# A change to a kernel

A Trainium2 kernel in raw Bass. Each change is traced through the code before it is run; then its result is given, and at the end why.

## The inputs

The reference program's inputs, by name, type and shape:

~~~text
x: float32 [4, 512, 256]
ctx_1024: float32 [4, 512, 256]
mask_BxS2_bf1: bool [4, 512]
g_xattn: float32 [1]
g_ffn: float32 [1]
L0_xattn_W_q: float32 [256, 256]
L0_xattn_b_q: float32 [256]
L0_xattn_W_k: float32 [256, 256]
L0_xattn_b_k: float32 [256]
L0_xattn_W_v: float32 [256, 256]
L0_xattn_b_v: float32 [256]
L0_xattn_W_o: float32 [256, 256]
L0_xattn_b_o: float32 [256]
L0_ffn_gate_w: float32 [16, 256]
L0_ffn_w1: float32 [16, 256, 1024]
L0_ffn_w2: float32 [16, 1024, 256]
~~~

## The kernel

This version passes the check below. Parts that the changes do not touch are left out, as marked.

~~~python
from contextlib import ExitStack
import concourse.bass as bass
from concourse import mybir
F32 = mybir.dt.float32
BF16 = mybir.dt.bfloat16
U32 = mybir.dt.uint32
ALU = mybir.AluOpType
ACT = mybir.ActivationFunctionType
AX = mybir.AxisListType
P = 128
WINDOW = 64
HEADS = 16
EPS = 1e-5
MASKED = 1e30
DROPPED = 8192.0
# ... lines 16 to 19 left out
def flamingo_kernel(nc, x, ctx_in, mask, g_xattn, g_ffn, W_q, b_q, W_k, b_k, W_v, b_v, W_o, b_o,
                    gate_w, w1, w2, out):
    B, S, D = x.shape
    E, _, F = w1.shape
    T = S // P
    KD = D // P
# ... lines 26 to 30 left out
    CAP = capacity(B * S, E)
    SR = CAP // 2
    REST = CAP - P
    ROW = 2 * D + 2
    UNITS = 2 * KD * 4
    CHUNKS = UNITS // 4
# ... lines 37 to 41 left out
    with es:
        def sb(name, shape, dt=F32):
            return es.enter_context(nc.sbuf_tensor(name, shape, dt))
        def sem(name):
            return es.enter_context(nc.semaphore(name))
        ident = sb("ident", [P, P])
        idle_rows = sb("idle_rows", [P, 512], BF16)
        head_mask = sb("head_mask", [P, HG])
        parity_mask = sb("parity_mask", [P, 2])
        causal = sb("causal", [P, 2 * WINDOW], BF16)
        before = sb("before", [P, P], BF16)
        ones = sb("ones", [P, P], BF16)
        countdown = sb("countdown", [P, T, E])
        token_no = sb("token_no", [P, B * T])
# ... lines 56 to 59 left out
        tanh_g = sb("tanh_g", [P, 2])
# ... lines 61 to 67 left out
        key_valid = sb("key_valid", [P, WINDOW + S], BF16)
        mask_next = [sb(f"mask_next{i}", [P, 2, NW // 2, 2 * WINDOW], BF16) for i in range(2)]
        mask_now = sb("mask_now", [P, 2, NW // 2, 2 * WINDOW], BF16)
# ... lines 71 to 76 stand in the diff
        xn = sb("xn", [P, T, D])
        stats = sb("stats", [P, B, T, 6])
# ... lines 79 to 94 left out
        attT = sb("attT", [P, KD, S])
        rows = [sb(f"rows{i}", [P, T, ROW]) for i in range(2)]
# ... lines 97 to 99 left out
        rstd2 = sb("rstd2", [P, 2, T])
        x1nT = sb("x1nT", [P, KD, S])
        top = sb("top", [P, T])
        lowered = sb("lowered", [P, T, E])
        exps = sb("exps", [P, T, E])
        marks = sb("marks", [P, T, E])
        best = sb("best", [P, T])
        onehot = sb("onehot", [P, T, E], BF16)
        seen = sb("seen", [P, E], BF16)
# ... lines 109 to 115 stand in the diff
        rank = sb("rank", [P, T])
        past = sb("past", [P, T])
        slot_f = sb("slot_f", [P, T])
        slot = [sb(f"slot{i}", [P, T], U32) for i in range(2)]
# ... lines 120 to 127 left out
        bank = [es.enter_context(nc.psum_tensor(f"bank{i}", [P, 512], F32)) for i in range(8)]
        ps_scores, ps_probsT, ps_wide, ps_misc = bank[0:4], bank[4:6], bank[6], bank[7]
        project_home, x1nT_home = (ps_misc, ps_wide), (ps_wide, ps_misc)
        route_home, count_home = ps_wide, ps_wide
# ... lines 132 to 136 left out
        w_in = [sem(f"w_in_{w}") for w in "qkvog"]
        v_shifted = [sem("v_shifted_early"), sem("v_shifted_late")]
        prefilled, x1_out = sem("prefilled"), [sem(f"x1_out{i}") for i in range(2)]
        scattered = [sem(f"scattered{i}") for i in range(2)]
# ... lines 141 to 146 left out
        const_step, consts_ready, empty_ready = sem("const_step"), sem("consts_ready"), sem("empty_ready")
# ... lines 148 to 159 left out
        scores_ready, scores_taken = sem("scores_ready"), sem("scores_taken")
        exp_done, r_total_ready, probs_ready = sem("exp_done"), sem("r_total_ready"), sem("probs_ready")
        probsT_ready = sem("probsT_ready")
        probsT_taken = [sem("probsT_taken_dve"), sem("probsT_taken_act")]
        att_ready, att_even, att_taken = sem("att_ready"), sem("att_even"), sem("att_taken")
        o_ready, x1_ready = sem("o_ready"), sem("x1_ready")
        x1_stat, x1_meanvar, x1_eps, x1_rstd = sem("x1_stat"), sem("x1_meanvar"), sem("x1_eps"), sem("x1_rstd")
        x1n_ready = sem("x1n_ready")
# ... lines 168 to 176 stand in the diff
        y_taken, rest_taken = sem("y_taken"), [sem(f"rest_taken{j}") for j in range(4)]
        def value(n, per, k):
            return n * per + k
        def window(n, i):
            half, g, wi = i // 8, i // 4 % 2, i % 4
            if n == LAST and half == 1:
                return wi // 2, 4 + 2 * g + wi % 2
            return g, half * 4 + wi
        M_BANKS = [range(0, 3), range(3, 6), range(6, 8)]
# ... lines 186 to 219 stand in the diff
            def load_ctx(n):
                if n > 0:
                    sp.wait_ge(ctxT_ready, value(n - 1, 2, 2))
                sp.dma_start(ctx_rows[:], ctx_in[n].rearrange("(t p) d -> p t d", p=P)).then_inc(ctx_in_s, 16)
            def shift_v(n, m):
                sp.wait_ge(v_taken, value(n, 2, m + 1))
                first, t0, t1 = max(2 * m, 1), 2 * m, 2 * m + 2
                sp.dma_start(v_shift[WINDOW:P, t0:t1, :], v[0:WINDOW, t0:t1, :]).then_inc(v_shifted[m], 16)
                sp.dma_start(v_shift[0:WINDOW, first:t1, :], v[WINDOW:P, first - 1:t1 - 1, :]).then_inc(v_shifted[m], 16)
            def store_x1(n):
                sp.wait_ge(x1_ready, value(n, 2, 2 if n < LAST else 3))
                sp.dma_start(out[n].rearrange("(t p) d -> p t d", p=P), rows[n % 2][:, :, D:2 * D]).then_inc(x1_out[n % 2], 16)
# ... lines 232 to 325 left out
        def _(pool):
# ... lines 327 to 377 left out
            def mask_of(n):
# ... lines 379 to 386 left out
                for e in range(2):
                    keys = key_valid[:, e * WINDOW:e * WINDOW + S].rearrange("p (w k) -> p w k", k=2 * WINDOW)
                    pool.tensor_tensor(mask_next[n % 2][:, e], keys,
                                       causal[:].unsqueeze(1).to_broadcast([P, NW // 2, 2 * WINDOW]),
                                       ALU.mult).then_inc(mask_ready, 1)
            def base_of(n):
# ... lines 393 to 396 left out
                pool.tensor_tensor(x_all[:, n], x_all[:, n], bias_og[:].unsqueeze(1).to_broadcast([P, T, D]),
                                   ALU.add).then_inc(x_based, 1)
            def norm(n, i):
                if not 0 <= n < B:
                    return
                pool.wait_ge(r_total_ready, value(n, UNITS, i + 1))
                pool.tensor_tensor(probs[:, i % NP_], probs[:, i % NP_],
                                   r_total[:, i % NP_].unsqueeze(2).to_broadcast([P, PAIRS, 2 * WINDOW]),
                                   ALU.mult).then_inc(probs_ready, 1)
# ... lines 406 to 416 stand in the diff
                pool.indirect_dma_start(out=queue, out_offset=bass.IndirectOffsetOnAxis(ap=slot[n % 2][:, t:t + 1], axis=0),
                                        in_=rows[n % 2][:, t, :], in_offset=None, bounds_check=E * CAP - 1,
                                        oob_is_err=False).then_inc(scattered[n % 2], 16)
# ... lines 420 to 504 left out
        def _(act):
# ... lines 506 to 527 left out
            def take_ctxT(n, k, ps):
# ... lines 529 to 532 left out
                act.activation(ctxT[:, k], ps[:], ACT.Copy).then_inc(ctxT_taken, 1)
            def take_k(n, g, ps):
# ... lines 535 to 537 left out
                if n > 0:
                    act.wait_ge(scores_ready, value(n - 1, CHUNKS, 3 + g))
                act.activation(kT[:, g, WINDOW:], ps[:], ACT.Identity,
                               bias=bias_qk_raw[:, 1, g:g + 1]).then_inc(k_taken, 1)
            def exp(n, i):
                if not 0 <= n < B:
                    return
                act.wait_ge(scores_taken, value(n, UNITS, i + 1))
                for j in range(PAIRS):
# ... lines 547 to 553 stand in the diff
                if i >= NT:
                    act.wait_ge(att_ready, value(n, CHUNKS, (i - NT) // 4 + 1))
# ... lines 556 to 562 stand in the diff
                act.wait_ge(x1nT_ready, value(n, 2, m + 1))
                ts = part(n, m)
# ... lines 565 to 576 stand in the diff
                    act.activation(gateT[:], ps[:, 0:KD * E].rearrange("p (k e) -> p k e", e=E), ACT.Copy
                                   ).then_inc(wT_taken[4], 1)
                take_x1nT(n, 1)
            take_wT(0, 1, bank[4])
# ... lines 581 to 589 left out
            act.activation(tanh_g[:], gates[:], ACT.Tanh).then_inc(tanh_ready, 1)
# ... lines 591 to 647 left out
            take_probsT(LAST, 7)
            exp(LAST, 12)
            exp(LAST, 13)
            exp(LAST, 14)
# ... lines 652 to 665 stand in the diff
                    if not first:
                        act.wait_ge(rest_ready, e - 1)
                        act.wait_ge(y_ready, e - 1)
                    n = len(ms) * CAP
# ... lines 670 to 677 left out
        def _(dve):
# ... lines 679 to 719 left out
            def low_of(n, i):
                if not 0 <= n < B:
                    return
                _, w = window(n, i)
# ... lines 724 to 733 left out
                last.then_inc(scores_taken, 1)
            def r_total_of(n, i):
                if not 0 <= n < B:
                    return
                dve.wait_ge(exp_done, value(n, UNITS, i + 1))
                dve.reciprocal(r_total[:, i % NP_], total[:, i % NP_]).then_inc(r_total_ready, 1)
            def take_probsT(n, i):
                if not 0 <= n < B:
                    return
                dve.wait_ge(probsT_ready, value(n, UNITS, i + 1))
                if i >= NT:
                    dve.wait_ge(att_ready, value(n, CHUNKS, (i - NT) // 4 + 1))
                elif n > 0:
# ... lines 747 to 768 stand in the diff
            def x1_of(n, k):
                if not 0 <= n < B:
                    return
                dve.wait_ge(o_ready, value(n, 2, k + 1))
                dve.wait_ge(x_based, n + 1)
                if n > 1:
                    dve.wait_ge(x1_out[n % 2], 16 * (n // 2))
                    dve.wait_ge(scattered[n % 2], 16 * T * (n // 2))
                ts = part(n, k)
                dve.scalar_tensor_tensor(rows[n % 2][:, ts[0]:ts[-1] + 1, D:2 * D],
                                         o_bank(n, k)[:, 0:len(ts) * D].rearrange("p (t d) -> p t d", d=D), tanh_g[:, 0:1],
                                         x_all[:, n, ts[0]:ts[-1] + 1], ALU.mult, ALU.add).then_inc(x1_ready, 1)
            def x1_stats(n, m):
                if not 0 <= n < B:
                    return
                dve.wait_ge(x1_ready, value(n, 2, m + 1))
                for t in part(n, m):
                    last = dve.bn_stats(stats2[:, n % 2, t], rows[n % 2][:, t, D:2 * D])
                last.then_inc(x1_stat, 1)
                dve.wait_ge(x1_stat, value(n, 2, m + 1))
                dve.sem_inc(dve_waited, 1)
                for t in part(n, m):
                    last = dve.bn_aggr(mean_var2[:, n % 2, t], stats2[:, n % 2, t])
                last.then_inc(x1_meanvar, 1)
            def x1_norm(n, m):
                if not 0 <= n < B:
                    return
                dve.wait_ge(x1_rstd, value(n, 2, m + 1))
                for t in part(n, m):
# ... lines 798 to 882 stand in the diff
                    dve.tensor_copy(wT[:, 3], ps[:].rearrange("p (k d) -> p k d", k=KD)).then_inc(wT_taken[3], 1)
                    return
                x1_of(n, 1)
                x1_stats(n, 1)
# ... lines 887 to 891 left out
            for k in range(KD):
                dve.wait_ge(ctxT_ready, k + 1)
                dve.tensor_copy(ctxT[:, k], bank[k][:]).then_inc(ctxT_taken, 1)
            dve.wait_ge(parity_ready, 1)
            dve.tensor_scalar(scale_q[:], parity_mask[:], -float(HD) ** -0.5, None, ALU.mult).then_inc(scale_ready, 1)
            dve.wait_ge(bias_in, 2 * 16)
            for e in range(2):
                dve.tensor_scalar(bias_q[:, e], bias_qk_raw[:, 0], parity_mask[:, e:e + 1], -float(HD) ** -0.5,
                                  ALU.mult, ALU.mult).then_inc(scale_ready, 1)
# ... lines 901 to 909 left out
            dve.tensor_scalar(bias_og[:], bias_o[:], tanh_g[:, 0:1], None, ALU.mult).then_inc(bias_ready, 2)
            x_stats(2)
            for b in range(LAST):
# ... lines 913 to 922 left out
                take_att(b - 1, 3)
                take_v(b, 0, ps_misc)
                r_total_of(b, 4)
                take_probsT(b, 0)
# ... lines 927 to 932 stand in the diff
                low_of(b, 9)
                r_total_of(b, 7)
                low_of(b, 10)
                take_v(b, 1, ps_misc)
# ... lines 937 to 1011 left out
            choose(LAST - 1)
            r_total_of(LAST, 14)
            take_probsT(LAST, 10)
# ... lines 1015 to 1042 stand in the diff
                    dve.wait_ge(hidden_ready, 3 * e - 3)
                dve.tensor_copy(xdT[i % 2][:], ps_xdT[i % 2][:, 0:KD * CAP].rearrange("p (k c) -> p k c", c=CAP)
                                ).then_inc(xdT_taken, 1)
            def take_place(turn, i):
                dve.wait_ge(base_in[i], 32 * turn + 32)
                dve.tensor_copy(place[i][0:REST, 1:2], base[i][0:REST, 1, D + 1:D + 2])
                dve.tensor_copy(place[i][:, 0:1], base[i][:, 0, D + 1:D + 2]).then_inc(place_ready, 1)
            def add_rest(e, i, j):
# ... lines 1051 to 1053 left out
                dve.scalar_tensor_tensor(rest[:, 0:D], ps_rest[i % 2][j * REST:(j + 1) * REST, 0:D], rest[:, D:D + 1],
                                         rest[:, 0:D], ALU.mult, ALU.add).then_inc(rest_taken[j], 1)
            def take_rest(e, i):
                dve.wait_ge(rest_ready, e + 1)
                for j in range(4):
                    add_rest(e, i, j)
            def take_y(e, i):
                dve.wait_ge(y_ready, e + 1)
                dve.scalar_tensor_tensor(base[i][:, 0, 0:D], ps_y[:, 0:D], base[i][:, 0, D:D + 1], base[i][:, 0, 0:D],
                                         ALU.mult, ALU.add).then_inc(y_taken, 1)
# ... lines 1064 to 1078 stand in the diff
            for i in (0, 2):
                pair(0, i, True, False)
            with dve.Fori(1, E // NQ - 1) as turn:
# ... lines 1082 to 1086 left out
        def _(pe):
            def keep_warm(ps, times):
                for _ in range(times):
                    pe.matmul(ps[:], idle_rows[:, 0:P], idle_rows[:], start=True, stop=True)
            def wT_of(i, ps):
                pe.wait_ge(w_in[i], 16)
                for k in range(KD):
                    for d in range(KD):
                        last = pe.transpose(ps[:, k * D + d * P:k * D + (d + 1) * P],
# ... lines 1096 to 1102 stand in the diff
            def xnT_of(n, k, ps):
                if not 0 <= n < B:
# ... lines 1105 to 1164 left out
            def probsT_of(n, i):
                if not 0 <= n < B:
                    return
                pe.wait_ge(probs_ready, value(n, UNITS, i + 1))
                if i >= 2 or n > 0:
                    pe.wait_ge(probsT_taken[i % 2], value(n, UNITS // 2, i // 2))
                for j in range(PAIRS):
                    last = pe.transpose(ps_probsT[i % 2][:, j * P:(j + 1) * P], probs[:, i % NP_, j], ident[:])
                last.then_inc(probsT_ready, 1)
            def attend(n, c):
                if not 0 <= n < B:
                    return
                half = c // 2
                for copied in probsT_taken:
# ... lines 1179 to 1185 stand in the diff
                for wi in range(4):
                    i = 4 * c + wi
# ... lines 1188 to 1194 stand in the diff
            def project(n, m):
                if not 0 <= n < B:
                    return
                ts = part(n, m)
                pe.wait_ge(att_taken, value(n, CHUNKS, CHUNKS // 2 * (m + 1) if n < LAST else m + 2))
                if n == 0 and m == 0:
                    pe.wait_ge(wT_taken[3], 1)
                for t in ts:
                    for g in range(KD):
                        last = pe.matmul(o_bank(n, m)[:, (t - ts[0]) * D:(t - ts[0] + 1) * D], attT[:, g, t * P:(t + 1) * P],
                                         wT[:, 3, g], start=(g == 0), stop=(g == KD - 1))
                last.then_inc(o_ready, 1)
# ... lines 1207 to 1248 stand in the diff
                pe.wait_ge(probsT_taken[0], B * UNITS // 2)
                for k in range(KD):
                    for s in range(2):
                        pe.matmul(ps_xdT[0][:, k * CAP + s * SR:k * CAP + (s + 1) * SR], q_rows[0][:, s, k * P:(k + 1) * P],
                                  ident[0:SR, 0:SR], start=(k == 0 and s == 0), stop=False, skip_group_check=True)
            def dispatch(n, ts):
                for t in ts:
                    pe.wait_ge(at_slot_ready[n % 2], t + 1)
                    for k in range(KD):
                        last = pe.matmul(ps_xdT[0][:, k * CAP:(k + 1) * CAP], rows[n % 2][:, t, k * P:(k + 1) * P],
                                         at_slot[n % 2][:, t], start=False, stop=(n == LAST and t == T - 1),
                                         skip_group_check=True)
                if n == LAST and ts[-1] == T - 1:
                    last.then_inc(xdT_ready, 1)
# ... lines 1263 to 1291 left out
            for b in range(LAST):
                first = b == 0
# ... lines 1294 to 1395 left out
            pe.wait_ge(x1_ready, value(LAST - 1, 2, 2))
# ... lines 1397 to 1399 left out
            pe.wait_ge(att_taken, value(LAST, CHUNKS, 1))
# ... lines 1401 to 1403 left out
            pe.wait_ge(x1nT_taken, value(LAST - 1, 2, 2))
# ... lines 1405 to 1407 left out
            route(LAST - 1)
            probsT_of(LAST, 10)
            pe.wait_ge(att_taken, value(LAST, CHUNKS, 2))
# ... lines 1411 to 1450 stand in the diff
                if not first:
                    pe.wait_ge(xdT_taken, e - 1)
# ... lines 1453 to 1482 left out
            def rest_product(turn, i, first):
                e = NQ * turn + i
                pe.wait_ge(w2_in[i % 2], loaded(turn, i))
                pe.wait_ge(gelu_done, 3 * e + 3)
                if not first:
                    pe.wait_ge(rest_taken[3], e - 1)
                for step in range(KF // 4):
                    for j in range(4):
                        k = KF // 4 * j + step
                        last = pe.matmul(ps_rest[i % 2][j * REST:(j + 1) * REST, 0:D], hidden[i % 2][:, k, P:CAP],
                                         w2_sb[i % 2][:, k], start=(step == 0), stop=(step == KF // 4 - 1))
                last.then_inc(rest_ready, 1)
# ... lines 1495 to 1514 stand in the diff
            with pe.Fori(1, E // NQ - 1) as turn:
                for i in (0, 2):
# ... lines 1517 to 1543 left out
~~~

## The check

Each version is built for the chip and then run in the instruction-level simulator with its race detector on. The run must end, and the outputs must be finite and agree with the reference within bounds. A version can fail by a data race, a semaphore race, a deadlock, NaN or inf, wrong values, a read of memory that it has not written, or a refusal by the build. The simulator fills memory that was never written with NaN and refuses most reads of bytes that still belong to an earlier tile.

## Change 1, to the kernel above

~~~diff
--- before.py
+++ after.py
@@ -71,6 +71,8 @@
         w_raw = sb("w_raw", [P, 4, KD, D])
         gate_raw = sb("gate_raw", [E, D])
         wT = sb("wT", [P, 4, KD, D])
+        gate_stats = sb("gate_stats", [E, 6])
+        gate_mean = sb("gate_mean", [E, 2])
         gateT = sb("gateT", [P, KD, E])
         x_all = sb("x_all", [P, B, T, D])
         ctx_rows = sb("ctx_rows", [P, T, D])
@@ -109,7 +111,6 @@
         seen_add = sb("seen_add", [P, E])
         expsum = sb("expsum", [P, T])
         r_expsum = sb("r_expsum", [P, T])
-        slot_no = [sb(f"slot_no{i}", [P, T]) for i in range(2)]
         slot_iota = sb("slot_iota", [P, CAP])
         at_slot = [sb(f"at_slot{i}", [P, T, CAP]) for i in range(2)]
         ranks = sb("ranks", [P, T, E])
@@ -168,9 +169,10 @@
         x1nT_ready, x1nT_taken = sem("x1nT_ready"), sem("x1nT_taken")
         logits_ready, logits_taken, exps_ready = sem("logits_ready"), sem("logits_taken"), sem("exps_ready")
         router_step, onehot_ready, weights_ready = sem("router_step"), sem("onehot_ready"), sem("weights_ready")
-        last_step = sem("last_step")
         counts_ready, counts_taken, slots_ready = sem("counts_ready"), sem("counts_taken"), sem("slots_ready")
-        slot_no_ready, at_slot_ready = sem("slot_no_ready"), [sem(f"at_slot_ready{i}") for i in range(2)]
+        at_slot_ready = [sem(f"at_slot_ready{i}") for i in range(2)]
+        gate_stat, gate_meaned, gate_centred = sem("gate_stat"), sem("gate_meaned"), sem("gate_centred")
+        last_recip, last_weights_ready = sem("last_recip"), sem("last_weights_ready")
         xdT_ready, xdT_taken, place_ready = sem("xdT_ready"), sem("xdT_taken"), sem("place_ready")
         hidden_ready, gelu_done = sem("hidden_ready"), sem("gelu_done")
         rest_ready, y_ready = sem("rest_ready"), sem("y_ready")
@@ -186,34 +188,39 @@
         T_LAG = 3
         RANK_STEPS = 5
         LAST = B - 1
+        def att_bank(n, c):
+            return {2: bank[0], 3: bank[1]}.get(c, ps_wide) if n == LAST else ps_wide
         def o_bank(n, m):
             if n == LAST:
-                return (ps_wide, ps_misc, ps_scores[0])[m]
+                return (ps_wide, ps_wide, bank[5])[m]
             if n == LAST - 1:
                 return (ps_misc, ps_wide)[m]
             return project_home[m]
         def x1nT_bank(n, m):
             if n == LAST:
-                return (ps_misc, ps_misc, ps_scores[1])[m]
+                return (bank[2], bank[0], bank[1])[m]
             if n == LAST - 1:
                 return (ps_wide, ps_wide)[m]
             return x1nT_home[m]
-        def logits_bank(n, m):
+        def logits_bank(n):
             if n == LAST:
-                return (ps_misc, ps_scores[2])[m]
+                return bank[3]
             return ps_misc if n == LAST - 1 else route_home
-        def counts_bank(n, m):
-            if n == LAST:
-                return (ps_wide, ps_scores[3])[m]
-            return ps_misc if n == LAST - 1 else count_home
-        def tiles(n, m):
-            return (range(0, T - 1), range(T - 1, T))[m] if n == LAST else range(T)
+        def counts_bank(n):
+            return ps_misc if n >= LAST - 1 else count_home
         def part(n, k):
             return (range(0, 2), range(2, 3), range(3, 4))[k] if n == LAST else range(2 * k, 2 * k + 2)
+        def att_views(n, c):
+            half, g = c // 2, c % 2
+            if n == LAST and half == 1:
+                src = att_bank(n, c)[:].rearrange("p (g w e q) -> p g w e q", g=2, w=2, e=2)
+                dst = attT[:, :, c * P:(c + 1) * P].rearrange("p g (w q) -> p g w q", q=WINDOW)
+                return dst, src[:, :, :, 0], src[:, :, :, 1]
+            src = att_bank(n, c)[:].rearrange("p (w e q) -> p w e q", w=4, e=2)
+            dst = attT[:, g, half * 4 * WINDOW:(half + 1) * 4 * WINDOW].rearrange("p (w q) -> p w q", q=WINDOW)
+            return dst, src[:, :, 0], src[:, :, 1]
         def part_of(n, t):
             return max(t - 1, 0) if n == LAST else t // 2
-        def piece(n, m):
-            return n + m
         block = es.enter_context(nc.Block())
         @block.sync
         def _(sp):
@@ -406,11 +413,13 @@
             def scatter(n, t):
                 if not 0 <= n < B:
                     return
-                m = 1 if n == LAST and t == T - 1 else 0
                 pool.wait_ge(prefilled, 16)
-                pool.wait_ge(slots_ready, piece(n, m) + 1)
-                pool.wait_ge(weights_ready, 2 * piece(n, m) + 2)
-                pool.wait_ge(x1n_ready, value(n, 2, 2 + m))
+                pool.wait_ge(slots_ready, n + 1)
+                if n < LAST:
+                    pool.wait_ge(weights_ready, 2 * n + 2)
+                else:
+                    pool.wait_ge(last_weights_ready, 2)
+                pool.wait_ge(x1n_ready, value(n, 2, 2 if n < LAST else part_of(n, t) + 1))
                 if n == LAST - 1:
                     pool.wait_ge(rows_in[0], 16)
                 pool.sem_inc(pool_waited, 1)
@@ -547,7 +556,7 @@
                     last = act.activation(probs[:, i % NP_, j], probs[:, i % NP_, j], ACT.Exp, scale=-1.0,
                                           bias=low[:, i % NP_, j:j + 1], accum_out=total[:, i % NP_, j:j + 1])
                 last.then_inc(exp_done, 1)
-            def take_probsT(n, i):
+            def take_probsT(n, i, side=1):
                 if not 0 <= n < B:
                     return
                 act.wait_ge(probsT_ready, value(n, UNITS, i + 1))
@@ -556,7 +565,7 @@
                 elif n > 0:
                     act.wait_ge(att_ready, value(n - 1, CHUNKS, (UNITS + i - NT) // 4 + 1))
                 act.activation(probsT[:, i % NT], ps_probsT[i % 2][:].rearrange("p (j q) -> p j q", j=PAIRS),
-                               ACT.Copy).then_inc(probsT_taken[1], 1)
+                               ACT.Copy).then_inc(probsT_taken[side], 1)
             def take_x1nT(n, m):
                 if not 0 <= n < B:
                     return
@@ -565,12 +574,32 @@
                 act.activation(x1nT[:, :, ts[0] * P:(ts[-1] + 1) * P],
                                x1nT_bank(n, m)[:, 0:KD * len(ts) * P].rearrange("p (k t) -> p k t", k=KD),
                                ACT.Copy).then_inc(x1nT_taken, 1)
-            def exp_logits(n, m=0):
-                if not 0 <= n < B:
-                    return
-                ts = slice(tiles(n, m)[0], tiles(n, m)[-1] + 1)
-                act.wait_ge(logits_taken, piece(n, m) + 1)
-                act.activation(exps[:, ts], lowered[:, ts], ACT.Exp).then_inc(exps_ready, 1)
+            def exp_logits(n):
+                if not 0 <= n < B:
+                    return
+                act.wait_ge(logits_taken, n + 1)
+                act.activation(exps[:], lowered[:], ACT.Exp).then_inc(exps_ready, 1)
+            def write_last_tokens():
+                act.wait_ge(consts_ready, 2)
+                act.wait_ge(scattered[LAST % 2], 16 * T * (LAST // 2))
+                act.activation(rows[LAST % 2][:, :, 2 * D + 1], token_no[:, LAST * T:(LAST + 1) * T], ACT.Copy
+                               ).then_inc(last_weights_ready, 1)
+            def exp_last_logits():
+                act.wait_ge(logits_taken, LAST + 1)
+                act.wait_ge(x1_rstd, value(LAST, 2, 3))
+                for t in range(T):
+                    last = act.activation(exps[:, t], lowered[:, t], ACT.Exp, scale=rstd2[:, LAST % 2, t:t + 1],
+                                          accum_out=expsum[:, t:t + 1])
+                last.then_inc(exps_ready, 1)
+            def last_weights():
+                act.wait_ge(last_recip, 1)
+                act.activation(rows[LAST % 2][:, :, 2 * D], r_expsum[:], ACT.Copy, scale=tanh_g[:, 1:2]
+                               ).then_inc(last_weights_ready, 1)
+            def take_even_att(n, c):
+                act.wait_ge(att_ready, value(n, CHUNKS, c + 1))
+                act.wait_ge(o_ready, value(n - 1, 2, c // 2 + 1))
+                dst, even, _ = att_views(n, c)
+                act.activation(dst, even, ACT.Copy, scale=parity_mask[:, 0:1]).then_inc(att_even, 1)
             def take_x1nT_or_gate(n, ps):
                 if n < 0:
                     act.wait_ge(wT_ready, 5)
@@ -652,14 +681,18 @@
             take_probsT(LAST, 9)
             exp(LAST, 15)
             take_probsT(LAST, 11)
+            take_probsT(LAST, 12, 0)
             exp_logits(LAST - 1)
             take_probsT(LAST, 13)
+            take_probsT(LAST, 14, 0)
             take_probsT(LAST, 15)
             take_x1nT(LAST, 0)
+            take_even_att(LAST, 3)
+            write_last_tokens()
             take_x1nT(LAST, 1)
-            exp_logits(LAST, 0)
             take_x1nT(LAST, 2)
-            exp_logits(LAST, 1)
+            exp_last_logits()
+            last_weights()
             def gelu(e, i, first):
                 for m, ms in enumerate(M_BANKS):
                     act.wait_ge(hidden_ready, 3 * e + m + 1)
@@ -747,22 +780,15 @@
                     dve.wait_ge(att_ready, value(n - 1, CHUNKS, (UNITS + i - NT) // 4 + 1))
                 dve.tensor_copy(probsT[:, i % NT], ps_probsT[i % 2][:].rearrange("p (j q) -> p j q", j=PAIRS)
                                 ).then_inc(probsT_taken[0], 1)
-            def take_att(n, c):
-                if not 0 <= n < B:
-                    return
-                half, g = c // 2, c % 2
-                dve.wait_ge(att_ready, value(n, CHUNKS, c + 1))
-                if n > 0:
-                    dve.wait_ge(o_ready, value(n - 1, 2, half + 1))
-                if n == LAST and half == 1:
-                    src = ps_wide[:].rearrange("p (g w e q) -> p g w e q", g=2, w=2, e=2)
-                    dst = attT[:, :, c * P:(c + 1) * P].rearrange("p g (w q) -> p g w q", q=WINDOW)
-                    even, odd = src[:, :, :, 0], src[:, :, :, 1]
-                else:
-                    src = ps_wide[:].rearrange("p (w e q) -> p w e q", w=4, e=2)
-                    dst = attT[:, g, half * 4 * WINDOW:(half + 1) * 4 * WINDOW].rearrange("p (w q) -> p w q", q=WINDOW)
-                    even, odd = src[:, :, 0], src[:, :, 1]
-                dve.tensor_scalar(dst, even, parity_mask[:, 0:1], None, ALU.mult).then_inc(att_even, 1)
+            def take_att(n, c, even_here=True):
+                if not 0 <= n < B:
+                    return
+                dst, even, odd = att_views(n, c)
+                if even_here:
+                    dve.wait_ge(att_ready, value(n, CHUNKS, c + 1))
+                    if n > 0:
+                        dve.wait_ge(o_ready, value(n - 1, 2, c // 2 + 1))
+                    dve.tensor_scalar(dst, even, parity_mask[:, 0:1], None, ALU.mult).then_inc(att_even, 1)
                 dve.wait_ge(att_even, value(n, CHUNKS, c + 1))
                 dve.scalar_tensor_tensor(dst, odd, parity_mask[:, 1:2], dst, ALU.mult, ALU.add
                                          ).then_inc(att_taken, 1)
@@ -798,85 +824,80 @@
                     last = dve.tensor_scalar(rows[n % 2][:, t, 0:D], rows[n % 2][:, t, D:2 * D], mean_var2[:, n % 2, t, 0:1],
                                              rstd2[:, n % 2, t:t + 1], ALU.subtract, ALU.mult)
                 last.then_inc(x1n_ready, 1)
-            def router_steps(n, m):
-                return 0 if m == 1 else (RANK_STEPS + 3) * n
-            def step_of(n, m):
-                return last_step if m == 1 else router_step
-            def span(n, m):
-                return slice(tiles(n, m)[0], tiles(n, m)[-1] + 1)
-            def choose(n, m=0):
+            def centre_gate():
+                dve.wait_ge(w_in[4], 16)
+                dve.bn_stats(gate_stats[:], gate_raw[:]).then_inc(gate_stat, 1)
+                dve.wait_ge(gate_stat, 1)
+                dve.bn_aggr(gate_mean[:], gate_stats[:]).then_inc(gate_meaned, 1)
+                dve.wait_ge(gate_meaned, 1)
+                dve.tensor_scalar(gate_raw[:], gate_raw[:], gate_mean[:, 0:1], None, ALU.subtract).then_inc(gate_centred, 1)
+            def router_steps(n):
+                return (RANK_STEPS + 3) * n
+            def choose(n):
                 if not 0 <= n < B:
                     return
                 def done(k):
-                    dve.wait_ge(step_of(n, m), router_steps(n, m) + k)
-                ts = span(n, m)
-                N = len(tiles(n, m))
-                dve.wait_ge(logits_ready, piece(n, m) + 1)
-                logits = logits_bank(n, m)[:, ts.start * E:ts.stop * E].rearrange("p (t e) -> p t e", e=E)
-                dve.tensor_reduce(top[:, ts], logits, AX.X, ALU.max).then_inc(step_of(n, m), 1)
+                    dve.wait_ge(router_step, router_steps(n) + k)
+                dve.wait_ge(logits_ready, n + 1)
+                logits = logits_bank(n)[:, 0:T * E].rearrange("p (t e) -> p t e", e=E)
+                dve.tensor_reduce(top[:], logits, AX.X, ALU.max).then_inc(router_step, 1)
                 done(1)
-                dve.tensor_tensor(lowered[:, ts], logits, top[:, ts].unsqueeze(2).to_broadcast([P, N, E]), ALU.subtract
+                dve.tensor_tensor(lowered[:], logits, top[:].unsqueeze(2).to_broadcast([P, T, E]), ALU.subtract
                                   ).then_inc(logits_taken, 1)
-                dve.wait_ge(logits_taken, piece(n, m) + 1)
-                dve.scalar_tensor_tensor(marks[:, ts], lowered[:, ts], 0.0, countdown[:, ts], ALU.is_ge, ALU.mult
-                                         ).then_inc(step_of(n, m), 1)
+                dve.wait_ge(logits_taken, n + 1)
+                dve.scalar_tensor_tensor(marks[:], lowered[:], 0.0, countdown[:], ALU.is_ge, ALU.mult
+                                         ).then_inc(router_step, 1)
                 done(2)
-                dve.tensor_reduce(best[:, ts], marks[:, ts], AX.X, ALU.max).then_inc(step_of(n, m), 1)
+                dve.tensor_reduce(best[:], marks[:], AX.X, ALU.max).then_inc(router_step, 1)
                 done(3)
-                dve.tensor_tensor(onehot[:, ts], marks[:, ts], best[:, ts].unsqueeze(2).to_broadcast([P, N, E]),
+                dve.tensor_tensor(onehot[:], marks[:], best[:].unsqueeze(2).to_broadcast([P, T, E]),
                                   ALU.is_equal).then_inc(onehot_ready, 1)
-            def weights_of(n, m=0, step=3):
+            def weights_of(n, step=3):
                 if not 0 <= n < B:
                     return
                 def done(k):
-                    dve.wait_ge(step_of(n, m), router_steps(n, m) + step + k)
-                ts = span(n, m)
-                dve.wait_ge(exps_ready, piece(n, m) + 1)
-                dve.tensor_reduce(expsum[:, ts], exps[:, ts], AX.X, ALU.add).then_inc(step_of(n, m), 1)
+                    dve.wait_ge(router_step, router_steps(n) + step + k)
+                dve.wait_ge(exps_ready, n + 1)
+                dve.tensor_reduce(expsum[:], exps[:], AX.X, ALU.add).then_inc(router_step, 1)
                 done(1)
-                dve.reciprocal(r_expsum[:, ts], expsum[:, ts]).then_inc(step_of(n, m), 1)
+                dve.reciprocal(r_expsum[:], expsum[:]).then_inc(router_step, 1)
                 done(2)
-                dve.tensor_scalar(rows[n % 2][:, ts, 2 * D], r_expsum[:, ts], tanh_g[:, 1:2], None, ALU.mult
+                dve.tensor_scalar(rows[n % 2][:, :, 2 * D], r_expsum[:], tanh_g[:, 1:2], None, ALU.mult
                                   ).then_inc(weights_ready, 1)
-                dve.tensor_copy(rows[n % 2][:, ts, 2 * D + 1], token_no[:, n * T + ts.start:n * T + ts.stop]
-                                ).then_inc(weights_ready, 1)
-            def rank_of(n, m=0, step=5):
+                dve.tensor_copy(rows[n % 2][:, :, 2 * D + 1], token_no[:, n * T:(n + 1) * T]).then_inc(weights_ready, 1)
+            def last_reciprocals():
+                dve.wait_ge(exps_ready, LAST + 1)
+                dve.reciprocal(r_expsum[:], expsum[:]).then_inc(last_recip, 1)
+            def rank_of(n, step=5):
                 if not 0 <= n < B:
                     return
                 def done(k):
-                    dve.wait_ge(step_of(n, m), router_steps(n, m) + step + k)
-                ts = span(n, m)
-                dve.wait_ge(counts_ready, piece(n, m) + 1)
-                counts = counts_bank(n, m)[:, ts.start * E:ts.stop * E].rearrange("p (t e) -> p t e", e=E)
-                dve.tensor_tensor(ranks[:, ts], counts, onehot[:, ts], ALU.mult).then_inc(counts_taken, 1)
-                dve.wait_ge(counts_taken, piece(n, m) + 1)
-                dve.tensor_reduce(rank[:, ts], ranks[:, ts], AX.X, ALU.add).then_inc(step_of(n, m), 1)
+                    dve.wait_ge(router_step, router_steps(n) + step + k)
+                dve.wait_ge(counts_ready, n + 1)
+                counts = counts_bank(n)[:, 0:T * E].rearrange("p (t e) -> p t e", e=E)
+                dve.tensor_tensor(ranks[:], counts, onehot[:], ALU.mult).then_inc(counts_taken, 1)
+                dve.wait_ge(counts_taken, n + 1)
+                dve.tensor_reduce(rank[:], ranks[:], AX.X, ALU.add).then_inc(router_step, 1)
                 if n < LAST:
                     dve.tensor_reduce(seen_add[:], onehot[:].rearrange("p t e -> p e t"), AX.X, ALU.add
-                                      ).then_inc(step_of(n, m), 1)
+                                      ).then_inc(router_step, 1)
                     step += 1
                 done(1)
                 if n < LAST:
                     dve.tensor_tensor(seen[:], seen[:], seen_add[:], ALU.add)
-                dve.tensor_scalar(past[:, ts], rank[:, ts], float(CAP), DROPPED, ALU.is_ge, ALU.mult)
-                dve.scalar_tensor_tensor(slot_f[:, ts], best[:, ts], -float(CAP), rank[:, ts], ALU.mult, ALU.add
-                                         ).then_inc(step_of(n, m), 1)
+                dve.tensor_scalar(past[:], rank[:], float(CAP), DROPPED, ALU.is_ge, ALU.mult)
+                dve.scalar_tensor_tensor(slot_f[:], best[:], -float(CAP), rank[:], ALU.mult, ALU.add
+                                         ).then_inc(router_step, 1)
                 done(2)
                 if n > 1:
                     dve.wait_ge(scattered[n % 2], 16 * T * (n // 2))
-                if n >= LAST - 1:
-                    dve.scalar_tensor_tensor(slot_no[n % 2][:, ts], slot_f[:, ts], float(E * CAP), past[:, ts], ALU.add,
-                                             ALU.add).then_inc(slot_no_ready, 1)
-                    dve.wait_ge(slot_no_ready, piece(n, m) - LAST + 2)
-                    dve.tensor_copy(slot[n % 2][:, ts], slot_no[n % 2][:, ts]).then_inc(slots_ready, 1)
-                    return
-                dve.scalar_tensor_tensor(slot[n % 2][:, ts], slot_f[:, ts], float(E * CAP), past[:, ts], ALU.add, ALU.add
+                dve.scalar_tensor_tensor(slot[n % 2][:], slot_f[:], float(E * CAP), past[:], ALU.add, ALU.add
                                          ).then_inc(slots_ready, 1)
-            def mark_slots(n, m=0):
-                dve.wait_ge(slot_no_ready, piece(n, m) - LAST + 2)
-                for t in tiles(n, m):
-                    dve.tensor_scalar(at_slot[n % 2][:, t], slot_iota[:], slot_no[n % 2][:, t:t + 1], None, ALU.is_equal
-                                      ).then_inc(at_slot_ready[n % 2], 1)
+            def mark_slots(n):
+                dve.wait_ge(counts_ready, n + 1)
+                for t in range(T):
+                    dve.tensor_scalar(at_slot[n % 2][:, t], slot_iota[:], counts_bank(n)[:, t * E:t * E + 1],
+                                      marks[:, t, 0:1], ALU.is_equal, ALU.min).then_inc(at_slot_ready[n % 2], 1)
             def x1_or_W_o(n, ps):
                 if n < 0:
                     dve.wait_ge(wT_ready, 4)
@@ -927,6 +948,8 @@
                 r_total_of(b, 5)
                 low_of(b, 8)
                 r_total_of(b, 6)
+                if b == 0:
+                    centre_gate()
                 x1_norm(b - 1, 0)
                 x1_or_W_o(b - 1, ps_wide)
                 take_probsT(b, 2)
@@ -1015,28 +1038,22 @@
             r_total_of(LAST, 15)
             x1_of(LAST, 0)
             x1_stats(LAST, 0)
-            take_probsT(LAST, 12)
             take_att(LAST, 2)
-            take_probsT(LAST, 14)
+            mark_slots(LAST - 1)
             rank_of(LAST - 1, step=3)
+            x1_of(LAST, 1)
             weights_of(LAST - 1, step=6)
+            take_att(LAST, 3, even_here=False)
+            x1_stats(LAST, 1)
             x1_norm(LAST, 0)
-            x1_of(LAST, 1)
-            x1_stats(LAST, 1)
-            take_att(LAST, 3)
-            x1_norm(LAST, 1)
-            mark_slots(LAST - 1)
             x1_of(LAST, 2)
             x1_stats(LAST, 2)
+            x1_norm(LAST, 1)
+            choose(LAST)
             x1_norm(LAST, 2)
-            choose(LAST, 0)
-            weights_of(LAST, 0)
-            rank_of(LAST, 0)
-            choose(LAST, 1)
-            mark_slots(LAST, 0)
-            rank_of(LAST, 1, step=3)
-            mark_slots(LAST, 1)
-            weights_of(LAST, 1, step=5)
+            mark_slots(LAST)
+            rank_of(LAST, step=3)
+            last_reciprocals()
             def take_xd(e, i, first):
                 dve.wait_ge(xdT_ready, e + 1)
                 if not first:
@@ -1064,15 +1081,18 @@
             def pair(turn, i, early, late):
                 e = NQ * turn + i
                 first = early and i == 0
-                take_place(turn, i)
                 if first:
                     take_xd(e + 1, 1, True)
+                take_place(turn, i)
                 take_y(e, i)
+                if first:
+                    take_rest(e, i)
                 take_place(turn, i + 1)
                 if not (late and i == 2):
                     for ahead in (2, 3):
                         take_xd(e + ahead, ahead, False)
-                take_rest(e, i)
+                if not first:
+                    take_rest(e, i)
                 take_rest(e + 1, i + 1)
                 take_y(e + 1, i + 1)
             take_xd(0, 0, True)
@@ -1096,7 +1116,7 @@
                                             w_raw[:, i, d, k * P:(k + 1) * P], ident[:])
                 last.then_inc(wT_ready, 1)
             def gateT_of(ps):
-                pe.wait_ge(w_in[4], 16)
+                pe.wait_ge(gate_centred, 1)
                 for k in range(KD):
                     last = pe.transpose(ps[:, k * E:(k + 1) * E], gate_raw[:, k * P:(k + 1) * P], ident[0:E, 0:E])
                 last.then_inc(wT_ready, 1)
@@ -1179,7 +1199,9 @@
                     pe.wait_ge(copied, value(n, UNITS // 2, 2 * c + 2))
                 pe.wait_ge(v_taken, value(n, 2, half + 1))
                 pe.wait_ge(v_shifted[half], 32 * (n + 1))
-                if c > 0:
+                if n == LAST and half == 1:
+                    pe.wait_ge(scores_taken, B * UNITS)
+                elif c > 0:
                     pe.wait_ge(att_taken, value(n, CHUNKS, c))
                 elif n > 0:
                     pe.wait_ge(att_taken, value(n - 1, CHUNKS, CHUNKS))
@@ -1188,7 +1210,7 @@
                     g, w = window(n, i)
                     src = v if w % 2 else v_shift
                     for j in range(PAIRS):
-                        last = pe.matmul(ps_wide[j * 32:(j + 1) * 32, wi * P:(wi + 1) * P],
+                        last = pe.matmul(att_bank(n, c)[j * 32:(j + 1) * 32, wi * P:(wi + 1) * P],
                                          src[:, w // 2, g * P + j * 32:g * P + (j + 1) * 32], probsT[:, i % NT, j],
                                          start=True, stop=True)
                 last.then_inc(att_ready, 1)
@@ -1207,42 +1229,44 @@
             def x1nT_of(n, m):
                 if not 0 <= n < B:
                     return
-                pe.wait_ge(x1n_ready, value(n, 2, m + 1))
+                if n == LAST:
+                    pe.wait_ge(x1_ready, value(n, 2, m + 1))
+                else:
+                    pe.wait_ge(x1n_ready, value(n, 2, m + 1))
+                c0 = D if n == LAST else 0
                 ts = part(n, m)
                 for k in range(KD):
                     for i, t in enumerate(ts):
                         place_ = len(ts) * k + i
                         last = pe.transpose(x1nT_bank(n, m)[:, place_ * P:(place_ + 1) * P],
-                                            rows[n % 2][:, t, k * P:(k + 1) * P], ident[:])
+                                            rows[n % 2][:, t, c0 + k * P:c0 + (k + 1) * P], ident[:])
                 last.then_inc(x1nT_ready, 1)
-            def route(n, m=0):
+            def route(n, ts=range(T)):
                 if not 0 <= n < B:
                     return
                 if n == 0:
                     pe.wait_ge(wT_taken[4], 1)
-                for t in tiles(n, m):
+                for t in ts:
                     pe.wait_ge(x1nT_taken, value(n, 2, 1 + part_of(n, t)))
                     for k in range(KD):
-                        last = pe.matmul(logits_bank(n, m)[:, t * E:(t + 1) * E], x1nT[:, k, t * P:(t + 1) * P],
+                        last = pe.matmul(logits_bank(n)[:, t * E:(t + 1) * E], x1nT[:, k, t * P:(t + 1) * P],
                                          gateT[:, k], start=(k == 0), stop=(k == KD - 1))
-                last.then_inc(logits_ready, 1)
-            def count(n, m=0):
-                if not 0 <= n < B:
-                    return
-                ts = tiles(n, m)
-                first_t, end_t = ts[0], ts[-1] + 1
-                pe.wait_ge(onehot_ready, piece(n, m) + 1)
+                if ts[-1] == T - 1:
+                    last.then_inc(logits_ready, 1)
+            def count(n):
+                if not 0 <= n < B:
+                    return
+                pe.wait_ge(onehot_ready, n + 1)
                 if n > 0:
                     pe.wait_ge(slots_ready, n)
-                bank_ = counts_bank(n, m)[:, first_t * E:end_t * E]
-                pe.matmul(bank_, ones[:], seen[:].unsqueeze(1).to_broadcast([P, len(ts), E]), start=True, stop=False,
+                bank_ = counts_bank(n)[:, 0:T * E]
+                pe.matmul(bank_, ones[:], seen[:].unsqueeze(1).to_broadcast([P, T, E]), start=True, stop=False,
                           skip_group_check=True)
-                for t in range(end_t - 1):
-                    past_t = max(t + 1, first_t)
-                    pe.matmul(bank_[:, (past_t - first_t) * E:], ones[:],
-                              onehot[:, t:t + 1].to_broadcast([P, end_t - past_t, E]), start=False, stop=False,
+                for t in range(T - 1):
+                    pe.matmul(bank_[:, (t + 1) * E:], ones[:],
+                              onehot[:, t:t + 1].to_broadcast([P, T - t - 1, E]), start=False, stop=False,
                               skip_group_check=True)
-                pe.matmul(bank_, before[:], onehot[:, first_t:end_t], start=False, stop=True, skip_group_check=True
+                pe.matmul(bank_, before[:], onehot[:], start=False, stop=True, skip_group_check=True
                           ).then_inc(counts_ready, 1)
             def queued_xdT():
                 pe.wait_ge(rows_in[0], 16)
@@ -1411,40 +1435,29 @@
             project(LAST, 0)
             probsT_of(LAST, 11)
             probsT_of(LAST, 12)
-            pe.wait_ge(scores_taken, B * UNITS)
-            keep_warm(ps_scores[3], 1)
-            pe.wait_ge(x1_ready, value(LAST, 2, 1))
             attend(LAST, 2)
             probsT_of(LAST, 13)
-            probsT_of(LAST, 14)
             pe.wait_ge(logits_taken, LAST - 1 + 1)
             count(LAST - 1)
+            probsT_of(LAST, 14)
+            x1nT_of(LAST, 0)
             probsT_of(LAST, 15)
-            pe.wait_ge(counts_taken, LAST - 1 + 1)
             project(LAST, 1)
             attend(LAST, 3)
+            queued_xdT()
+            project(LAST, 2)
             pe.wait_ge(x1_ready, value(LAST, 2, 2))
-            x1nT_of(LAST, 0)
-            queued_xdT()
-            keep_warm(ps_scores[3], 2)
-            project(LAST, 2)
-            pe.wait_ge(x1nT_taken, value(LAST, 2, 1))
             x1nT_of(LAST, 1)
+            route(LAST, range(0, 2))
+            x1nT_of(LAST, 2)
+            route(LAST, range(2, 3))
             dispatch(LAST - 1, range(0, 1))
-            pe.wait_ge(x1nT_taken, value(LAST, 2, 2))
-            route(LAST, 0)
-            dispatch(LAST - 1, range(1, 2))
-            pe.wait_ge(att_taken, value(LAST, CHUNKS, 4))
-            x1nT_of(LAST, 2)
-            dispatch(LAST - 1, range(2, 3))
-            count(LAST, 0)
-            route(LAST, 1)
+            route(LAST, range(3, T))
+            dispatch(LAST - 1, range(1, 3))
+            count(LAST)
             dispatch(LAST - 1, range(3, T))
-            keep_warm(ps_scores[3], 3)
-            count(LAST, 1)
-            dispatch(LAST, tiles(LAST, 0))
-            dispatch(LAST, tiles(LAST, 1))
-            keep_warm(ps_scores[3], 2)
+            dispatch(LAST, range(T))
+            keep_warm(ps_wide, 1)
             def xdT_of(turn, i, first):
                 e = NQ * turn + i
                 pe.wait_ge(rows_in[i], 16 * turn + 16)
@@ -1495,20 +1508,23 @@
             def pair(turn, i, early, late):
                 first = early and i == 0
                 first_product(turn, i, first)
+                if first:
+                    pe.wait_ge(slots_ready, B)
                 second_product(turn, i, first)
                 if first:
                     xdT_of(0, 1, True)
+                    rest_product(turn, i, first)
                 first_product(turn, i + 1, False)
                 if not (late and i == 2):
                     ahead = (turn, 2) if i == 0 else (turn + 1, 0)
                     for k in range(2):
                         xdT_of(ahead[0], ahead[1] + k, False)
-                rest_product(turn, i, first)
+                if not first:
+                    rest_product(turn, i, first)
                 rest_product(turn, i + 1, first)
                 second_product(turn, i + 1, False)
             pe.wait_ge(x1_ready, 2 * B + 1)
-            pe.wait_ge(logits_taken, B + 1)
-            pe.wait_ge(slots_ready, B + 1)
+            pe.wait_ge(logits_taken, B)
             pe.wait_ge(probsT_taken[1], B * UNITS // 2)
             for i in (0, 2):
                 pair(0, i, True, False)
~~~

### Trace

1. The diff, in order:
   - New SBUF gate_stats and gate_mean; slot_no removed. Semaphores last_step and slot_no_ready go; gate_stat, gate_meaned, gate_centred, last_recip and last_weights_ready arrive.
   - att_bank, o_bank, x1nT_bank, logits_bank and counts_bank are remapped for n == LAST; tiles and piece go.
   - Pool: scatter waits change.
   - ACT: take_probsT gains side; exp_last_logits, last_weights, write_last_tokens and take_even_att are new, and the tail is reordered.
   - DVE: take_att can skip its even half; centre_gate and last_reciprocals are new; mark_slots reads PSUM counts; tail and pair are reordered.
   - PE: gateT_of waits gate_centred; x1nT_of(LAST) transposes raw x1; route, count, tail and pair change.

2. Gate algebra. `x1nT_of` now uses `c0 = D` for LAST, so the logits are x1·(g − mean g) = (x1 − mean)·g, lacking only rstd. exp_last_logits applies `scale=rstd2[...]`. rstd is positive, so the maximum is the same. For earlier n, x1n sums to about zero, so centring leaves their logits unchanged. gate_raw is [E, D], and bn_stats runs over D, the right axis. Each of centre_gate's three steps waits for the one before. The values agree.

3. Could gateT_of deadlock on gate_centred? DVE runs centre_gate at b == 0 after `r_total_of(b, 6)` and just before x1_or_W_o(-1), which waits for wT_ready 4. The gate transpose is the fifth wT_ready. Its exact PE place is left out; the printed lines show no cycle.

4. Two engines now raise probsT_taken[0]: DVE up to unit 10, ACT for 12 and 14. Can a wait be met by the wrong increment? probsT_of(12) waits for 6 within LAST, which is unit 10's increment by DVE. ACT's take of 12 waits for probsT_ready 13, so its increment to 7 follows. probsT_of(14) waits for 7, and ACT then makes 8. The chain is serial. `attend(LAST,2)` wants 6, already established on PE by probsT_of(12); attend(LAST,3) wants 8. Closed.

5. att_even likewise has ACT making only LAST's fourth increment. take_even_att waits for att_ready 4; attend(LAST,3) follows project(LAST,1), which waits for att_taken 3, which DVE raises after its own att_even 3 wait. Ordered. DVE's odd half waits for att_even 4, so it sees dst and does not read bank[1] alongside ACT.

6. Banks for LAST. attend 2 and 3 write bank[0] and bank[1] after `scores_taken, B * UNITS`, so all score reads are done. x1nT part 0 uses bank[2] and logits use bank[3], under the same wait. x1nT part 1 reuses bank[0]: project(LAST,1) waited for att_taken 3. Part 2 reuses bank[1]: project(LAST,2) waited for att_taken 4. ps_wide holds o part 0 and then part 1: x1nT_of(LAST,0) waits for x1_ready 1 before project(LAST,1). bank[5] for o part 2 was probsT's odd bank; attend(LAST,3) wanted all of its takes. keep_warm(ps_wide, 1) follows x1_ready 2.

7. counts_bank is ps_misc for both LAST-1 and LAST. count(LAST-1) waits for logits_taken LAST. count(LAST) waits for slots_ready LAST, raised by rank_of(LAST-1), which stands after mark_slots(LAST-1) on DVE. The Trainium skill states that VectorE's queue is strict FIFO, and these writes and reads of counts are separated by that increment. Closed.

8. mark_slots correctness. It compares slot_iota with the count of expert 0 and takes the min with marks[:, t, 0:1]. slot_f uses best times −CAP plus E·CAP, so countdown is E for expert 0 and the slot is the rank itself. min(equal, E) is 0 or 1, and min(equal, 0) is 0. A rank at or beyond CAP matches nothing. marks is overwritten only by the later choose(LAST). Is a PSUM pointer scalar legal? The Trainium skill's PSUM page says at most one tensor input may come from PSUM and pointer scalars do not count; both scalars are fp32.

9. router_step counts, with 8 per n. For LAST-1: choose gives 3, rank_of(step=3) does reduce and seen_add to 5, done(1) with step 4 waits for 5, slot_f makes 6, done(2) waits for 6. weights_of(step=6) makes 7 and 8. For LAST: choose gives 3, the reduce makes 4, slot_f makes 5, and the waits are 4 and 5. All match.

10. Scatter for LAST waits for slots_ready LAST+1, last_weights_ready 2 and x1n_ready part 1, 1, 2, 3 for t = 0..3. ACT raises last_weights_ready once for tokens and once for weights, in its FIFO order. write_last_tokens waits for consts_ready and for the old scatters; with LAST = 3, say, LAST//2 = 1 earlier use of that parity. The weight write follows last_recip, which follows exps_ready. expsum's former reader, weights_of(LAST-1), precedes choose(LAST), which gates the new write.

11. Tail deadlock trial. PE: attend 2 needs ACT take 11; probsT_of(14) needs ACT take 12; count(LAST-1) needs choose(LAST-1), placed earlier on DVE. ACT's exp_logits(LAST-1) needs that too. DVE: mark_slots(LAST-1) needs count; x1_of(LAST,1) needs project 1, whose own wait is for take_att 2. take_att 3 needs ACT's even half, behind take_x1nT(LAST,0), which needs x1_ready 1. x1_of(LAST,2) needs project 2. choose(LAST) needs the last route, which needs x1_ready 3 and x1nT_taken. ACT's exp_last_logits follows. No cycle.

12. dispatch(LAST) reads normalised rows through at_slot_ready; mark_slots(LAST) stands after x1_norm(LAST,2). queued_xdT opens ps_xdT[0] after probsT_taken[0] reaches its total, unit 14 included.

13. Expert pair. PE drops slots_ready before first_product but holds it before second_product. logits_taken B, x1_ready 2B+1 and the x1nT_taken waits cover banks 0 to 3, 5 and ps_wide; ps_misc may still be being read then. The addresses of ps_y, ps_rest, ps_xdT and the hidden banks are left out. The DVE order, take_y(0) then take_rest(0), matches PE's second then rest product; take_xd(1) precedes them, so first_product(1) is not starved.

14. New operand forms: Copy with scale=parity_mask[:, 0:1] and tanh_g. The Trainium skill gives scale as an immediate or a per-partition pointer.

15. No fault follows from the printed lines. The riskiest new access is mark_slots reading ps_misc as a pointer scalar, closed by counts_ready and by count(LAST)'s slots_ready wait. What remains uncertain is the unseen bank map and gateT_of's place. The forecast is a pass.

Verdict before the run: it passes the check (chance of passing: 75 in 100).

### Result

The version passed the check. It also gave the right result on a Trainium2 chip.

## Why change 1 passed

A near version failed with a semaphore race:

~~~text
SemaphoreRace: Pool (I-622) waits for semaphore $198 weights_ready >= 6, which can be met by Activation (I-1310) (incremented it to 5), DVE (I-2438) (incremented it to 6) and also by DVE (I-2438) (incremented it to 6), DVE (I-2439) (incremented it to 7): on hardware the wait may pass after either.
~~~

From that version to this one:

~~~diff
--- before.py
+++ after.py
@@ -173,5 +173,5 @@
         at_slot_ready = [sem(f"at_slot_ready{i}") for i in range(2)]
         gate_stat, gate_meaned, gate_centred = sem("gate_stat"), sem("gate_meaned"), sem("gate_centred")
-        last_recip = sem("last_recip")
+        last_recip, last_weights_ready = sem("last_recip"), sem("last_weights_ready")
         xdT_ready, xdT_taken, place_ready = sem("xdT_ready"), sem("xdT_taken"), sem("place_ready")
         hidden_ready, gelu_done = sem("hidden_ready"), sem("gelu_done")
@@ -416,5 +416,8 @@
                 pool.wait_ge(prefilled, 16)
                 pool.wait_ge(slots_ready, n + 1)
-                pool.wait_ge(weights_ready, 2 * n + 2)
+                if n < LAST:
+                    pool.wait_ge(weights_ready, 2 * n + 2)
+                else:
+                    pool.wait_ge(last_weights_ready, 2)
                 pool.wait_ge(x1n_ready, value(n, 2, 2 if n < LAST else part_of(n, t) + 1))
                 if n == LAST - 1:
@@ -581,5 +584,5 @@
                 act.wait_ge(scattered[LAST % 2], 16 * T * (LAST // 2))
                 act.activation(rows[LAST % 2][:, :, 2 * D + 1], token_no[:, LAST * T:(LAST + 1) * T], ACT.Copy
-                               ).then_inc(weights_ready, 1)
+                               ).then_inc(last_weights_ready, 1)
             def exp_last_logits():
                 act.wait_ge(logits_taken, LAST + 1)
@@ -592,5 +595,5 @@
                 act.wait_ge(last_recip, 1)
                 act.activation(rows[LAST % 2][:, :, 2 * D], r_expsum[:], ACT.Copy, scale=tanh_g[:, 1:2]
-                               ).then_inc(weights_ready, 1)
+                               ).then_inc(last_weights_ready, 1)
             def take_even_att(n, c):
                 act.wait_ge(att_ready, value(n, CHUNKS, c + 1))
~~~

The easiest break is the weight and token columns of `rows`, now written by two engines for different n. `scatter(n, t)` for n = LAST - 1 waits on `weights_ready`, which the two DVE increments in `weights_of` raise; for LAST, ACT writes both columns, and `write_last_tokens` has no wait that orders it after `weights_of(LAST - 1)`.

In the near version ACT's increments went to `weights_ready` too. The message shows the Pool wait `weights_ready >= 6`, which is `2 * n + 2` for n = 2. ACT (I-1310), likely `write_last_tokens`, made it 5 and DVE (I-2438) made it 6, while I-2439 only made it 7. I-2438 and I-2439 are likely the two increments of `weights_of(LAST - 1)`. The wait could thus pass before the `tensor_copy` that writes `2 * D + 1`, and the scatter could send rows without their token numbers.

Here `last_weights_ready` takes ACT's two increments alone, and `pool.wait_ge(last_weights_ready, 2)` wants both. Both come from ACT, which the Trainium skill calls strict FIFO, so 2 means both columns stand. `weights_ready` is left to DVE. The deciding rule fits the message: an increment that a wait did not count, but could have counted in place of one that it did, must be ordered after the wait or after the increments that it counted.

The trace in hindsight. The forecast was right. Step 10 decided it, with "ACT raises last_weights_ready once for tokens and once for weights, in its FIFO order"; it did not ask what would follow if ACT shared `weights_ready`, and step 15 ranked the `mark_slots` read as the riskiest instead. The counts in steps 4 and 9 recount: 6, 7 and 8 for `probsT_taken[0]`; 8 router steps for LAST - 1, and 5 for LAST. The near message's 6 fits LAST = 3, which step 10 took as an example. Steps 3 and 13 rested on left-out lines, the place of `gateT_of` and the expert banks; step 8 inferred `countdown` from `slot_f`. The pass settles these doubts for this version, and the chip run agrees.

To carry over. When a change moves the last round's writes to another engine, check whether its increments share a semaphore with the earlier rounds. If nothing orders the two engines, an earlier round's wait can count the newcomer's increment in place of its own.
